# A change to a kernel

A Trainium2 kernel in Tile for eight cores. Each change is traced through the code before it is run; then its result is given, and at the end why.

## The inputs

From the reference program:

~~~python
kernel_name = 'mk_adaln_d1_jaxref_r8_9634cd'
~~~

The reference program's inputs, by name, type and shape, before any split over the cores:

~~~text
L0_attn_hidden_states: bfloat16 [4, 256, 256]
L0_attn_Wq: bfloat16 [256, 2048]
L0_attn_Wk: bfloat16 [256, 2048]
L0_attn_Wv: bfloat16 [256, 2048]
L0_attn_Wo: bfloat16 [2048, 256]
L0_ffn_w_gate: bfloat16 [1024, 256]
L0_ffn_w_up: bfloat16 [1024, 256]
L0_ffn_w_down: bfloat16 [256, 1024]
L0_c: bfloat16 [4, 256]
L0_wmod: bfloat16 [256, 1536]
~~~

## The kernel

This version passes the check below.

~~~python
import concourse.bass as bass
from concourse import mybir
from concourse.libnrt import (
    TRN2_NUM_CORES_PER_NODE,
    PhysicalAddress,
    get_dma_mask_from_physical,
    logical_to_physical_core_id,
)
BF = mybir.dt.bfloat16
F32 = mybir.dt.float32
U32 = mybir.dt.uint32
ALU = mybir.AluOpType
ACTF = mybir.ActivationFunctionType
AX = mybir.AxisListType
NEG = -1.0e30
ROOT_SCALE = 128.0 ** -0.25
EPS = 1e-5
ARMS = 4 * TRN2_NUM_CORES_PER_NODE
def input_shard_spec():
    pair = ("core_a", "core_b")
    return {
        "L0_attn_hidden_states": (pair, None, None),
        "L0_c": (pair, None),
        "L0_attn_Wq": (None, "hbm"),
        "L0_attn_Wk": (None, "hbm"),
        "L0_attn_Wv": (None, "hbm"),
        "L0_attn_Wo": ("hbm", None),
        "L0_ffn_w_gate": (pair + ("hbm",), None),
        "L0_ffn_w_up": (pair + ("hbm",), None),
        "L0_ffn_w_down": (None, pair + ("hbm",)),
    }
WARM, KEEP = 6, 4
ORDER = """Bp2 Bp3 Be2D Bp1 Be3D Bp0 Be1D Sp01 Be0A Bp5 X001 Bp6 X101 E001 Sp00 E101 Be6D Bp4 Be5A Mp X100 Be4A R01 Sp10
X000 Vp3 E100 Mr Ms N001D X110 Xo E000 Bp7 Mg Ve3A Sp02 R00 N101D N000G Gp Be7D E110 Vp2 Ge N100G X002 Sp03 X102
Ve2A Fp H3 X103 Tp00 E002 Fe Vp0 H1 E102 Te00 Vp1 E103 H5 X003 Sp12 R02 Ve0A X010 Sp11 N102G X012 Tp01 E003 X011
Fs H2 Ve1A R03 Te01 E010 N002G N103D Op00 N003D Op01 E011 X111 H7 Tp03 Oe00D Oe01A Tp02 Te03 E111 H0 Wp00 Te02
Wp01 E012 R11 H4 Op03 X112 Sp13 R10 Oe03A Op02 N110D N011G E112 N010D Wp03 X013 Tp10 Oe02A N111G R12 X113 E013
Wp02 Te10 N012G E113 Tp11 Pa Op10 N112G Te11 Oe10A R13 N013D Ps Op11 H6 N113D Tp12 Oe11A Tp13 Te12 Wp10 Te13
Wp11 Op12 Op13 Oe12A Oe13A Wp12 Rw rp Wp13 Rp D"""
def kernel(tc, ins, outs):
    nc = tc.nc
    x, c = ins["L0_attn_hidden_states"], ins["L0_c"]
    wq, wk, wv, wo = (ins["L0_attn_W" + k] for k in "qkvo")
    wg, wu, wd, wmod = ins["L0_ffn_w_gate"], ins["L0_ffn_w_up"], ins["L0_ffn_w_down"], ins["L0_wmod"]
    out = outs[0]
    PE, ACT, DVE, POOL = (mybir.EngineType.PE, mybir.EngineType.Activation, mybir.EngineType.DVE,
                          mybir.EngineType.Pool)
    with (
        tc.sbuf_pool(name="sb", bufs=1) as sb,
        tc.sbuf_pool(name="wk", bufs=8) as wkp,
        tc.psum_pool(name="ps3", bufs=3) as ps3,
        tc.psum_pool(name="ps", bufs=2) as ps,
        tc.psum_pool(name="ps1", bufs=1) as ps1,
    ):
        def psum(tag, shape, dt=F32):
            pool = {"acc": ps1, "proj": ps3}.get(tag, ps)
            return pool.tile(shape, dt, tag=tag, name=tag)
        xt = sb.tile([128, 2, 256], BF, name="xt")
        nc.sync.dma_start(out=xt[:], in_=x[:, :, :].rearrange("b (t p) d -> p (b t) d", p=128))
        cT = sb.tile([128, 2, 1], BF, name="cT")
        with nc.allow_non_contiguous_dma(reason="tiny"):
            nc.scalar.dma_start(out=cT[:], in_=c[:, :].rearrange("b (k p) -> p k b", p=128))
        nc.scalar.preload_act_table_set("natural_log_exp_and_others")
        wm = sb.tile([128, 2, 1536], BF, name="wm")
        wmv = wmod[:, :].rearrange("(k p) f -> p k f", p=128)
        wqs = sb.tile([128, 2, 1024], BF, name="wqs")
        wks = sb.tile([128, 2, 1024], BF, name="wks")
        wvs = sb.tile([128, 2, 1024], BF, name="wvs")
        wos = sb.tile([128, 8, 256], BF, name="wos")
        wgn = sb.tile([128, 256], BF, name="wgn")
        wun = sb.tile([128, 256], BF, name="wun")
        wdn = sb.tile([128, 2, 128], BF, name="wdn")
        def load_w(dst, src, hh):
            s = slice(512 * hh, 512 * hh + 512)
            nc.sync.dma_start(out=dst[:, :, s], in_=src[:, s].rearrange("(k p) f -> p k f", p=128))
        nc.sync.dma_start(out=wm[:, :, 0:512], in_=wmv[:, :, 0:512])
        load_w(wks, wk, 0)
        load_w(wqs, wq, 0)
        load_w(wvs, wv, 0)
        load_w(wks, wk, 1)
        load_w(wqs, wq, 1)
        nc.sync.dma_start(out=wm[:, :, 512:1536], in_=wmv[:, :, 512:1536])
        load_w(wvs, wv, 1)
        nc.sync.dma_start(out=wos[:], in_=wo[:, :].rearrange("(h p) f -> p h f", p=128))
        nc.sync.dma_start(out=wgn[:], in_=wg[:, :])
        nc.sync.dma_start(out=wun[:], in_=wu[:, :])
        nc.sync.dma_start(out=wdn[:], in_=wd[:, :].rearrange("(k p) f -> p k f", p=128))
        zer = sb.tile([128, 512], BF, name="zer")
        epst = sb.tile([128, 1], F32, name="epst")
        ident = sb.tile([128, 128], BF, name="ident")
        every = sb.tile([128, 8, 256], BF, name="every")
        part = sb.tile([128, 256], BF, name="part")
        recv = sb.tile([128, 8, 256], BF, name="recv")
        fin = sb.tile([128, 256], BF, name="fin")
        wmine = sb.tile([128, 768], BF, name="wmine")
        wall = sb.tile([128, 8, 768], BF, name="wall")
        st = sb.tile([128, 2, 6], F32, name="st")
        mv = sb.tile([128, 2, 2], F32, name="mv")
        rs = sb.tile([128, 2], F32, name="rs")
        xh = sb.tile([128, 2, 256], BF, name="xh")
        with tc.manual_schedule(engines={POOL}):
            nc.gpsimd.memset(ident[:].bitcast(U32), 0)
            nc.gpsimd.affine_select(out=ident[:], in_=ident[:], pattern=[[-1, 128]], compare_op=ALU.not_equal,
                                    fill=1.0, base=0, channel_multiplier=1)
            pid_p = nc.gpsimd.partition_id()
            half_p = nc.gpsimd.snap(pid_p % 2)
            nc.gpsimd.memset(every[:].rearrange("p r d -> p (r d)").bitcast(U32), 0)
        def ln_rstd(out, var, nm):
            lv = sb.tile([128, var.shape[1]], F32, name=nm)
            nc.scalar.activation(lv[:], var, ACTF.Ln, bias=epst[:])
            nc.scalar.activation(out, lv[:], ACTF.Exp, scale=-0.5)
        es = sb.tile([128, 2], F32, name="es")
        sl = sb.tile([128, 2], F32, name="sl")
        shl = sb.tile([128, 2, 2], BF, name="shl")
        def mod_matmuls(j0, n):
            mp = psum("pt", [128, n, 2])
            for j in range(n):
                for k in range(2):
                    nc.tensor.matmul(mp[:, j, :], wm[:, k, 128 * (j0 + j):128 * (j0 + j) + 128], shl[:, k, :],
                                     start=(k == 0), stop=(k == 1))
            return mp
        def modulate(dst, tps, m):
            nc.vector.tensor_scalar(dst[:, 0, :], tps[0][:], m[:, 2:3], m[:, 0:1], ALU.mult, ALU.add)
            nc.scalar.activation(dst[:, 1, :], tps[1][:], ACTF.Identity, bias=m[:, 1:2], scale=m[:, 3:4])
        with tc.collective(replica_groups=[list(range(8))], shared_outs=[wall[:], recv[:], every[:]], sems=3) as cc:
            hT = sb.tile([128, 2, 256], BF, name="hT")
            m1 = sb.tile([128, 4], F32, name="m1")
            warm = psum("s", [128, 512])
            with tc.manual_schedule(engines={PE, DVE}):
                nc.vector.memset(zer[:].bitcast(U32), 0)
                nc.vector.memset(epst[:], EPS)
                pid = nc.vector.partition_id()
                half = nc.vector.snap(pid % 2)
                half_t = nc.tensor.snap(nc.tensor.partition_id() % 2)
                own_t = nc.tensor.snap(half_t * 128)
                oth_t = nc.tensor.snap(128 - half_t * 128)
                peer = nc.vector.snap(nc.s_assert_within(
                    pid + 1 - half * 2, 0, 7,
                    skip_runtime_bounds_check_because="p^1 of a core index below 8 is below 8") * 256)
                for _ in range(WARM):
                    nc.tensor.matmul(warm[:], zer[:, 0:128], zer[:], start=True, stop=True)
                for t in range(2):
                    nc.vector.bn_stats(st[:, t, :], xt[:, t, :])
                nc.scalar.activation(es[:], cT[:, :, 0], ACTF.Exp, scale=-1.0)
                nc.vector.tensor_scalar(es[:], es[:], 1.0, None, ALU.add)
                nc.vector.bn_aggr(mv[:, 0, :], st[:, 0, :])
                nc.vector.reciprocal(es[:], es[:])
                nc.vector.bn_aggr(mv[:, 1, :], st[:, 1, :])
                ln_rstd(rs[:], mv[:, :, 1], "lv1")
                nc.vector.tensor_mul(sl[:], es[:], cT[:, :, 0])
                nc.vector.tensor_scalar(xh[:, 0, :], xt[:, 0, :], mv[:, 0, 0:1], None, ALU.subtract)
                nc.vector.tensor_copy(shl[:, :, 0], sl[:])
                nc.vector.tensor_scalar(xh[:, 1, :], xt[:, 1, :], mv[:, 1, 0:1], None, ALU.subtract)
                nc.vector.tensor_sub(shl[:, :, 1], sl[:], shl[:, :, 0])
                mp = mod_matmuls(0, 4)
                dg = sb.tile([128, 2, 128], BF, name="dg")
                for t in range(2):
                    nc.vector.tensor_scalar(dg[:, t, :], ident[:], rs[:, t:t + 1], None, ALU.mult)
                tps = []
                for k in range(2):
                    tp = psum("proj", [128, 256])
                    for t, at in ((0, oth_t), (1, own_t)):
                        nc.tensor.matmul(tp[:, bass.ds(at, 128)], xh[:, t, 128 * k:128 * k + 128], dg[:, t, :],
                                         start=True, stop=True)
                    tps.append(tp)
                nc.vector.tensor_reduce(m1[:], mp[:], AX.X, ALU.add)
                nc.vector.tensor_scalar(m1[:, 2:4], m1[:, 2:4], 1.0, None, ALU.add)
                modulate(hT, tps, m1)
            mask = sb.tile([128, 2, 256], BF, name="mask")
            maskq = sb.tile([128, 2, 256], BF, name="maskq")
            nc.gpsimd.memset(mask[:].rearrange("p a b -> p (a b)").bitcast(U32), 0)
            for t in range(2):
                m = mask[:, t, :]
                nc.gpsimd.affine_select(out=m, in_=m, pattern=[[-1, 256]], compare_op=ALU.is_ge, fill=NEG,
                                        base=31 + 128 * t, channel_multiplier=1)
                nc.gpsimd.affine_select(out=m, in_=m, pattern=[[1, 256]], compare_op=ALU.is_ge, fill=NEG,
                                        base=31 - 128 * t, channel_multiplier=-1)
                nc.gpsimd.memset(mask[:, t, 0:16], 0.0)
            nc.gpsimd.memset(mask[0:16, 0, :], 0.0)
            mflat = mask[:].rearrange("p a b -> p (a b)")
            for i in range(2):
                for j in range(2):
                    a0 = 256 * (1 - i) + 128 * (1 - j)
                    a1 = 256 * i + 128 * j
                    nc.gpsimd.tensor_copy(maskq[:, i, 128 * j:128 * j + 128],
                                          mflat[:, bass.ds(half_p * (a1 - a0) + a0, 128)])
            x_own = sb.tile([128, 256], BF, name="x_own")
            nc.gpsimd.tensor_copy(x_own[:], xt[:].rearrange("p t d -> p (t d)")[:, bass.ds(half_p * 256, 256)])
            qk = sb.tile([128, 8, 512], BF, name="qk")
            v = sb.tile([128, 2, 1024], BF, name="v")
            wog = sb.tile([128, 8, 256], BF, name="wog")
            wdg = sb.tile([128, 8, 256], BF, name="wdg")
            st_s, st_P, st_pT, st_oT = {}, {}, {}, {}
            acc = {}
            tiles = {}
            def evac(engine, dst, src, scale=None):
                if engine == "A":
                    if scale is None:
                        nc.scalar.copy(dst, src)
                    else:
                        nc.scalar.activation(dst, src, ACTF.Copy, scale=scale)
                elif scale is None:
                    nc.vector.tensor_copy(dst, src)
                else:
                    nc.vector.tensor_scalar(dst, src, scale, None, ALU.mult)
            def Bp(h):
                p = tiles["B", h] = psum("proj", [128, 512])
                cols = slice(128 * h, 128 * h + 128)
                for w, dst in ((wks, p[:, 256:512]), (wqs, p[:, 0:256])):
                    for k in range(2):
                        nc.tensor.matmul(dst, w[:, k, cols], hT[:, k, :], start=(k == 0), stop=(k == 1))
            def Be(h, engine):
                evac(engine, qk[:, h, :], tiles["B", h][:], ROOT_SCALE)
            def Vp(i):
                hh, t = divmod(i, 2)
                p = tiles["V", i] = psum("proj", [128, 512])
                for k in range(2):
                    nc.tensor.matmul(p[:], hT[:, k, 128 * t:128 * t + 128], wvs[:, k, 512 * hh:512 * hh + 512],
                                     start=(k == 0), stop=(k == 1))
            def Ve(i, engine):
                hh, t = divmod(i, 2)
                evac(engine, v[:, t, 512 * hh:512 * hh + 512], tiles["V", i][:])
            def Sp(ph, q):
                s = tiles["S", ph, q] = psum("s", [128, 2, 256])
                for j in range(2):
                    h = 2 * q + j
                    nc.tensor.matmul(s[:, j, :], qk[:, h, 128 * ph:128 * ph + 128], qk[:, h, 256:512],
                                     start=True, stop=True)
                for nm, shape, dt in (("nm", [128, 2], F32), ("sm", [128, 2], F32), ("ri", [128, 2], F32),
                                      ("P", [128, 2, 256], BF), ("Pn", [128, 2, 256], BF)):
                    tiles[nm, ph, q] = wkp.tile(shape, dt, name=nm)
            def X(j, ph, q):
                s = tiles["S", ph, q]
                nc.vector.tensor_tensor_reduce(s[:, j, :], s[:, j, :], maskq[:, ph, :], -1.0, 3.0e38,
                                               ALU.add, ALU.min, tiles["nm", ph, q][:, j:j + 1])
            def E(j, ph, q):
                nc.scalar.activation(tiles["P", ph, q][:, j, :], tiles["S", ph, q][:, j, :], ACTF.Exp,
                                     bias=tiles["nm", ph, q][:, j:j + 1], scale=-1.0,
                                     accum_out=tiles["sm", ph, q][:, j:j + 1])
            def R(ph, q):
                nc.vector.reciprocal(tiles["ri", ph, q][:], tiles["sm", ph, q][:])
            def N(j, ph, q, engine):
                P, Pn, ri = (tiles[nm, ph, q] for nm in ("P", "Pn", "ri"))
                if engine == "G":
                    nc.gpsimd.tensor_tensor(Pn[:, j, :], P[:, j, :], ri[:, j:j + 1].to_broadcast([128, 256]), ALU.mult)
                else:
                    nc.vector.tensor_scalar(Pn[:, j, :], P[:, j, :], ri[:, j:j + 1], None, ALU.mult)
            def Tp(ph, q):
                tp = tiles["T", ph, q] = psum("pt", [128, 2, 2, 128], BF)
                for j in range(2):
                    for k in range(2):
                        nc.tensor.transpose(tp[:, j, k, :], tiles["Pn", ph, q][:, j, 128 * k:128 * k + 128], ident[:])
            def Te(ph, q):
                pT = tiles["pT", ph, q] = wkp.tile([128, 2, 2, 128], BF, name="pT")
                nc.vector.tensor_copy(pT[:].bitcast(U32), tiles["T", ph, q][:].bitcast(U32))
            def Op(ph, q):
                o = tiles["O", ph, q] = psum("proj", [128, 2, 128])
                for j in range(2):
                    h = 2 * q + j
                    for k in range(2):
                        nc.tensor.matmul(o[:, j, :], v[:, k, 128 * h:128 * h + 128], tiles["pT", ph, q][:, j, k, :],
                                         start=(k == 0), stop=(k == 1))
            def Oe(ph, q, engine):
                oT = tiles["oT", ph, q] = wkp.tile([128, 2, 128], BF, name="oT")
                evac(engine, oT[:], tiles["O", ph, q][:])
            def Xo():
                acc[1] = psum("proj", [128, 1, 256])
                nc.tensor.matmul(acc[1][:, 0, :], ident[:], x_own[:], start=True, stop=False, skip_group_check=True)
            def Wp(ph, q, first=False, last=False):
                if ph == 0 and first:
                    acc[0] = psum("acc", [128, 1, 256])
                w = wog if ph else wos
                for j in range(2):
                    nc.tensor.matmul(acc[ph][:, 0, :], tiles["oT", ph, q][:, j, :], w[:, 2 * q + j, :],
                                     start=(ph == 0 and first and j == 0), stop=(last and j == 1),
                                     skip_group_check=True)
            def Pa():
                nc.vector.tensor_tensor(part[:], acc[0][:, 0, :], grow[:, 0:256], ALU.mult)
            def Ps():
                sent["part"] = cc.remote_dma_broadcast_einops(recv[:], part[:], remote_sem=cc.sems[1],
                                                              repeat="R p f -> S p R f")
            sent = {}
            msc = sb.tile([128, 4], F32, name="msc")
            grow = sb.tile([128, 512], BF, name="grow")
            gc = sb.tile([128, 2, 2, 1], BF, name="gc")
            m2 = sb.tile([128, 8], F32, name="m2")
            def Mp():
                tiles["M"] = mod_matmuls(4, 8)
            def Mr():
                nc.vector.tensor_reduce(m2[:], tiles["M"][:], AX.X, ALU.add)
            def Mg():
                g_in = m2[:].rearrange("p (a b) -> p a b", b=2)[:, 0:4:3, :]
                gt = sb.tile([128, 2, 2], F32, name="gt")
                gs = sb.tile([128, 2, 2], F32, name="gs")
                nc.vector.tensor_scalar(gt[:], g_in, 0.25, -0.25, ALU.max, ALU.add)
                nc.vector.tensor_scalar(gs[:], g_in, 0.0, 0.5, ALU.is_ge, ALU.mult)
                nc.vector.tensor_add(gt[:], gt[:], gs[:])
                nc.vector.scalar_tensor_tensor(gc[:, :, :, 0], g_in, -0.25, gt[:], ALU.min, ALU.add)
            def Ms():
                nc.gpsimd.tensor_copy(msc[:, 0:2], m2[:, 2:4])
                nc.gpsimd.tensor_scalar(msc[:, 2:4], m2[:, 4:6], 1.0, None, ALU.add)
            def Gp():
                gp = tiles["G"] = psum("pt", [128, 512])
                for i in range(4):
                    nc.tensor.matmul(gp[:, 128 * i:128 * i + 128], gc[:, i // 2, i % 2, :].to_broadcast([128, 128]),
                                     ident[:], start=True, stop=True)
            def Ge():
                nc.scalar.copy(grow[:], tiles["G"][:])
            def H(h):
                nc.gpsimd.tensor_tensor(wog[:, h, :], wos[:, h, :], grow[:, 0:256], ALU.mult)
            def Rw():
                cc.wait_inc(cc.sems[1], sent["part"], acquire=[recv[:]])
            def rp():
                tiles["rp"] = sb.tile([128, 256], BF, name="rp")
                nc.vector.tensor_copy(tiles["rp"][:], recv[:].rearrange("p r d -> p (r d)")[:, bass.ds(peer, 256)])
            def Rp(last=False):
                nc.tensor.matmul(acc[1][:, 0, :], ident[:], tiles["rp"][:], start=False, stop=last,
                                 skip_group_check=True)
            def Fp():
                tp = tiles["F"] = psum("pt", [128, 768], BF)
                for i, (src, k) in enumerate(((wgn, 0), (wgn, 1), (wun, 0), (wun, 1))):
                    nc.tensor.transpose(tp[:, 128 * i:128 * i + 128], src[:, 128 * k:128 * k + 128], ident[:])
                for k in range(2):
                    nc.tensor.transpose(tp[:, 512 + 128 * k:640 + 128 * k], wdn[:, k, :], ident[:])
            def Fe():
                nc.vector.tensor_copy(wmine[:].bitcast(U32), tiles["F"][:].bitcast(U32))
            def Fs():
                sent["w"] = cc.remote_dma_broadcast_einops(wall[:], wmine[:], remote_sem=cc.sems[0],
                                                           repeat="R p f -> S p R f")
            def D():
                cc.wait_inc(cc.sems[0], sent["w"], acquire=[wall[:]])
                for r in range(4):
                    nc.gpsimd.tensor_tensor(wdg[:, 2 * r:2 * r + 2, :], wall[:, 2 * r:2 * r + 2, 512:768],
                                            grow[:, None, 256:512].to_broadcast([128, 2, 256]), ALU.mult)
            stages = dict(Bp=Bp, Be=Be, Vp=Vp, Ve=Ve, Sp=Sp, X=X, E=E, R=R, N=N, Tp=Tp, Te=Te, Op=Op, Oe=Oe, Xo=Xo, Wp=Wp,
                          Pa=Pa, Ps=Ps, Mp=Mp, Mr=Mr, Mg=Mg, Ms=Ms, Gp=Gp, Ge=Ge, H=H, Rw=Rw, rp=rp, Rp=Rp, Fp=Fp, Fe=Fe,
                          Fs=Fs, D=D)
            order = ORDER.split()
            sums = ([i for i in order if i.startswith("Wp0")], [i for i in order if i.startswith("Wp1") or i == "Rp"])
            with tc.manual_schedule(engines={PE, POOL, DVE, ACT}):
                for item in order:
                    name = item.rstrip("ADG0123456789") or item
                    rest = item[len(name):]
                    args = [int(ch) if ch.isdigit() else ch for ch in rest]
                    kw = {}
                    if name == "Wp":
                        seq = sums[args[0]]
                        kw = dict(first=item == seq[0], last=item == seq[-1])
                    elif name == "Rp":
                        kw = dict(last=item == sums[1][-1])
                    stages[name](*args, **kw)
                x2 = acc[1]
                warm2 = psum("s", [128, 512])
                for _ in range(KEEP):
                    nc.tensor.matmul(warm2[:], zer[:, 0:128], zer[:], start=True, stop=True)
                st2 = sb.tile([128, 6], F32, name="st2")
                mv2 = sb.tile([128, 2], F32, name="mv2")
                rs2 = sb.tile([128, 1], F32, name="rs2")
                nc.vector.bn_stats(st2[:], x2[:, 0, :])
                nc.vector.bn_aggr(mv2[:], st2[:])
                ln_rstd(rs2[:], mv2[:, 1:2], "lv2")
                silu_first = sb.tile([128, 1], F32, name="silu_first")
                nc.scalar.activation(silu_first[:], rs2[:], ACTF.Silu)
                h2 = sb.tile([128, 256], BF, name="h2")
                nc.vector.tensor_scalar(h2[:], x2[:, 0, :], mv2[:, 0:1], None, ALU.subtract)
                dg2 = sb.tile([128, 128], BF, name="dg2")
                nc.vector.tensor_scalar(dg2[:], ident[:], rs2[:], None, ALU.mult)
                h2T = sb.tile([128, 2, 128], BF, name="h2T")
                tps = []
                for k in range(2):
                    tp = psum("pt", [128, 128])
                    nc.tensor.matmul(tp[:], h2[:, 128 * k:128 * k + 128], dg2[:], start=True, stop=True)
                    tps.append(tp)
                nc.tensor.matmul(warm2[:], zer[:, 0:128], zer[:], start=True, stop=True)
                for k in range(2):
                    nc.vector.tensor_scalar(h2T[:, k, :], tps[k][:], msc[:, 2 + k:3 + k], msc[:, k:k + 1],
                                            ALU.mult, ALU.add)
                gd = sb.tile([128, 8, 128], BF, name="gd")
                sgs = []
                def ffn_in(tag, q, off):
                    p = psum(tag, [128, 2, 128])
                    for i in range(2):
                        for k in range(2):
                            nc.tensor.matmul(p[:, i, :], wall[:, 2 * q + i, off + 128 * k:off + 128 * k + 128],
                                             h2T[:, k, :], start=(k == 0), stop=(k == 1))
                    return p
                def ffn_gate(q):
                    p = ffn_in("s", q, 0)
                    sg = wkp.tile([128, 2, 128], BF, name="sg")
                    nc.scalar.activation(sg[:], p[:], ACTF.Silu)
                    sgs.append(sg)
                def ffn_up(q):
                    p = ffn_in("proj" if q < 3 else "pt", q, 256)
                    nc.vector.tensor_tensor(gd[:, 2 * q:2 * q + 2, :], sgs[q][:], p[:], ALU.mult)
                for item in "g0 g1 u0 g2 u1 g3 u2 u3".split():
                    (ffn_gate if item[0] == "g" else ffn_up)(int(item[1]))
                for hb in range(8):
                    nc.tensor.matmul(x2[:, 0, :], gd[:, hb, :], wdg[:, hb, :], start=False, stop=(hb == 7),
                                     skip_group_check=True)
            nc.vector.tensor_copy(fin[:], x2[:, 0, :])
            for arm in tc.SwitchCoreId([POOL], n=ARMS):
                rank = arm.logical % 8
                src = int(arm) % TRN2_NUM_CORES_PER_NODE
                dst = logical_to_physical_core_id(arm.logical - rank, arm.node_id_4, trn_type="TRN2")
                pa = PhysicalAddress.from_phys(dst)
                engines = get_dma_mask_from_physical(src, dst)
                cc.remote_dma(every[:, rank, :], fin[:], remote_sem=cc.sems[2], pid=pa.pnc, routing_id=pa.rid,
                              dma_engine_mask=engines)
                if rank == 0:
                    total = sum(
                        bin(get_dma_mask_from_physical(
                            logical_to_physical_core_id(arm.logical + r, arm.node_id_4, trn_type="TRN2"), dst)).count("1")
                        for r in range(8))
                    cc.wait_inc(cc.sems[2], total, acquire=[every[:]])
        nc.sync.dma_start(out=out[:, :, :].flatten_outer_dims().rearrange("(r p) f -> p r f", r=8, p=128), in_=every[:])
~~~

## The check

Each version is built for the chip and then run in the instruction-level simulator with its race detector on. The run must end, and the outputs must be finite and agree with the reference within bounds. A version can fail by a data race, a semaphore race, a deadlock, NaN or inf, wrong values, a read of memory that it has not written, or a refusal by the build. The simulator fills memory that was never written with NaN and refuses most reads of bytes that still belong to an earlier tile. Tile gives a tile its slot at its first write; tiles of one tag take their slots in the order in which the code first writes them, while other ready work may be reordered; a deadlock over slots is found when the kernel is built.

## Change 1, to the kernel above

~~~diff
--- before.py
+++ after.py
@@ -30,13 +30,13 @@
         "L0_ffn_w_down": (None, pair + ("hbm",)),
     }
 WARM, KEEP = 6, 4
-ORDER = """Bp2 Bp3 Be2D Bp1 Be3D Bp0 Be1D Sp01 Be0A Bp5 X001 Bp6 X101 E001 Sp00 E101 Be6D Bp4 Be5A Mp X100 Be4A R01 Sp10
-X000 Vp3 E100 Mr Ms N001D X110 Xo E000 Bp7 Mg Ve3A Sp02 R00 N101D N000G Gp Be7D E110 Vp2 Ge N100G X002 Sp03 X102
-Ve2A Fp H3 X103 Tp00 E002 Fe Vp0 H1 E102 Te00 Vp1 E103 H5 X003 Sp12 R02 Ve0A X010 Sp11 N102G X012 Tp01 E003 X011
-Fs H2 Ve1A R03 Te01 E010 N002G N103D Op00 N003D Op01 E011 X111 H7 Tp03 Oe00D Oe01A Tp02 Te03 E111 H0 Wp00 Te02
-Wp01 E012 R11 H4 Op03 X112 Sp13 R10 Oe03A Op02 N110D N011G E112 N010D Wp03 X013 Tp10 Oe02A N111G R12 X113 E013
-Wp02 Te10 N012G E113 Tp11 Pa Op10 N112G Te11 Oe10A R13 N013D Ps Op11 H6 N113D Tp12 Oe11A Tp13 Te12 Wp10 Te13
-Wp11 Op12 Op13 Oe12A Oe13A Wp12 Rw rp Wp13 Rp D"""
+ORDER = """Bp1 Bp3 Be1A Vp0 Be3A Bp0 Ve0D Bp7 Be0D Bp6 Be7A Sp00 Be6A Xo Bp2 X100 X000 Sp03 E100 Mp X003 Be2A Vp2 Mr Ms
+X103 E003 Sp13 Mg Vp3 E103 Ve2D Gp E000 Sp10 R03 X113 Bp4 Ge N003D X010 Fp Ve3A H5 Be4D Sp01 E010 Bp5 Fe H2 E113
+Vp1 X001 H0 Be5A X101 N103D Ve1A H6 Sp02 R00 X013 Tp03 E101 X002 H7 N100D E001 X102 H1 E002 Te03 Sp12 R01 N000D
+H4 E102 Op03 X012 Tp00 Oe03A X112 N101G E012 Te00 Wp03 N001G Sp11 R02 E112 X110 Op00 N002D Fs E110 H3 N102D Tp01
+R12 X011 Tp02 Oe00A N012G Te01 E013 Wp00 R10 Te02 Op01 N112G E011 R13 N010D Op02 Oe01D N013G Tp12 Oe02A N110D
+Wp01 X111 N113G Wp02 Te12 E111 Tp10 Pa Op12 Te10 Tp13 Ps Oe12A R11 Op10 N011D N111D Wp12 Te13 Oe10A Tp11 Wp10
+Te11 Op13 Op11 Oe13D Oe11A Wp13 Wp11 Rw rp Rp D"""
 def kernel(tc, ins, outs):
     nc = tc.nc
     x, c = ins["L0_attn_hidden_states"], ins["L0_c"]
@@ -227,14 +227,15 @@
                     nc.tensor.matmul(s[:, j, :], qk[:, h, 128 * ph:128 * ph + 128], qk[:, h, 256:512],
                                      start=True, stop=True)
                 for nm, shape, dt in (("nm", [128, 2], F32), ("sm", [128, 2], F32), ("ri", [128, 2], F32),
+                                      ("neg", [128, 2, 256], F32),
                                       ("P", [128, 2, 256], BF), ("Pn", [128, 2, 256], BF)):
                     tiles[nm, ph, q] = wkp.tile(shape, dt, name=nm)
             def X(j, ph, q):
-                s = tiles["S", ph, q]
-                nc.vector.tensor_tensor_reduce(s[:, j, :], s[:, j, :], maskq[:, ph, :], -1.0, 3.0e38,
-                                               ALU.add, ALU.min, tiles["nm", ph, q][:, j:j + 1])
+                nc.vector.tensor_tensor_reduce(tiles["neg", ph, q][:, j, :], tiles["S", ph, q][:, j, :],
+                                               maskq[:, ph, :], -1.0, 3.0e38, ALU.add, ALU.min,
+                                               tiles["nm", ph, q][:, j:j + 1])
             def E(j, ph, q):
-                nc.scalar.activation(tiles["P", ph, q][:, j, :], tiles["S", ph, q][:, j, :], ACTF.Exp,
+                nc.scalar.activation(tiles["P", ph, q][:, j, :], tiles["neg", ph, q][:, j, :], ACTF.Exp,
                                      bias=tiles["nm", ph, q][:, j:j + 1], scale=-1.0,
                                      accum_out=tiles["sm", ph, q][:, j:j + 1])
             def R(ph, q):
~~~

### Trace

1. The hunks in order.
 - `ORDER`: every item is re-sequenced. This touches PSUM tags "s" (2 slots), "pt" (2), "proj" (3) and "acc" (1), and the order on PE, DVE, ACT and POOL.
 - `Sp`: a new tile `neg`, [128, 2, 256] F32, in `wkp` with 8 buffers.
 - `X`: its output moves from the PSUM tile S to `neg`.
 - `E`: its input moves from S to `neg`.

2. Space for `neg`. One tile is 2·256·4 = 2048 bytes per partition, so eight take 16 KiB. The large `sb` tiles come to about 84 KiB. The `wkp` tags P, Pn, pT (8 KiB each), oT and sg (4 KiB each) add about 33 KiB. The total, near 133 KiB, is far under the roughly 208 KiB the Trainium skill gives as usable ("SBUF — State Buffer").

3. Operands and values of `X` and `E`. `X` has one PSUM input (S), one SBUF input (`maskq`) and an SBUF fp32 output. The two-PSUM-input rule is not touched. It computes neg = −(s + mask), with `nm` as the minimum of neg. `E` computes exp(−neg + nm) = exp(s + mask − max), as before. Each `E` half j reads only the half that `X` with the same j wrote. There are eight (ph, q) pairs and eight `neg` buffers, so none is recycled. The values stand.

4. Is anything read before the item that writes it? Heads go Be1, Be3, Be0, Be7, Be6, Be2, Be4, Be5.
 - `Sp00` needs 0,1; `Sp03` and `Sp13` need 6,7; `Sp01` needs 2,3; `Sp02` needs 4,5 (`Be4D` and `Be5A` come earlier). All hold.
 - Every `E` follows its `X`. `R03` follows E003/E103; `R00` follows E100/E000; `R12` follows E012/E112; `R13` follows E113/E013; `R11` follows E011/E111.
 - Each `Tp` follows both of its `N` items, for example `N011D N111D` before `Tp11`. Each `Op` follows its `Te`, and all four `Ve` precede `Op03`.
 - H5, H2, H0, H6, H7, H1, H4, H3 are all present before `Wp12`.
 No unwritten read appears here.

5. Accumulation flags. `sums[0]` becomes Wp03, Wp00, Wp01, Wp02, so `Wp03` carries start and allocates acc[0], and `Wp02` stops before `Pa`. `sums[1]` is Wp12, Wp10, Wp13, Wp11, Rp, and `Rp` stops. `Xo` starts acc[1] before all of them. `Fs` still precedes `D`, and `Ps` precedes `Rw`. These close.

6. Slots of "proj" and "pt". In proj, B1 takes the third slot, B3 and V0 take the slots of the two `tps`, B0 follows `Be1A`, B7 follows `Be3A`, and B6 follows `Ve0D`. `Xo` takes B0's slot for good. After that two slots rotate: Op01 after `Oe03A`, Op02 after `Oe00A`, and at the end Op11 after `Oe10A`. In pt, M, G, F, T03, T00, T01, T02 and so on each find an earlier tile evacuated: Tp02 comes before `Te01` but after `Te00`. Both tags fit.

7. Slots of "s", two of them. `warm` is done after its matmuls.
 - S00 and S03 occupy the two. `Sp13` needs S00 free: X100 and X000 precede it, and `E` no longer holds S.
 - `Sp10` needs S03 free: X003 and X103 precede it. Now S13 and S10 are live.
 - Next is `Sp01`. By then only `X113` has read S13, and only `X010` has read S10.
 - The other readers are X013 and X110. X013 stands after `Sp02 R00`, and X110 after `E112`.
 So `Sp01` needs a third slot unless X013 or X110 can run first.

8. Can X013 run first? On DVE the written order is X113, N003D, X010, Be4D, Fe, X001, X101, N103D, R00, X013. X001 reads `tiles["S", 0, 1]`, which `Sp01` writes. `Sp01` waits for S13 (X013) or S10 (X110), and both stand behind X001 on DVE. In written order that is a cycle: Sp01 → X013 → X001 → Sp01. ACT offers no other release, because `E` does not read S any more.

9. Does the passing order contain the same pattern? There `Sp03` comes while S10 lacks X010 and S02 lacks X102. X102 stands before X103 on DVE, and E002 and E102 stand before E103 on ACT. S02 therefore frees without needing Sp03, and a free-pool allocator hands its slot over. Next, `Sp12` gets S03's slot after X003, E103 and E003. `Sp11` gets S10's after X010 and E010. The old list is thus feasible in strict engine order, and the new one is not. The old list gives no evidence that DVE may be reordered.

10. Does `tc.manual_schedule(engines={PE, POOL, DVE, ACT})` keep the written order? The name, and the interleaving of `ORDER` across four engines, point to the written order being the schedule. If ready work could still be hoisted on DVE, X013 depends only on S13, `maskq` and existing tiles, and would break the cycle. The lines that decide this are in the builder and not in the kernel; the uncertainty stays here.

11. Weighing. Operands, values, data order, the other tags and the remote sends close. The remaining fault is the "s" tag: three score tiles must be live at `Sp01` with two slots, and both releasing readers sit behind X001 on DVE. With the engine order kept, this is certain on every schedule and would be found at build time as a slot deadlock. A pass would need the scheduler to hoist X013. The forecast is a deadlock over the score slots.

Verdict before the run: it deadlocks (chance of passing: 27 in 100).

### Result

The version deadlocked.

~~~text
concourse.bass_interp.DeadlockException: Deadlock detected!
Tile s_396 (needed by I-397, InstMatmult from kernel.py::227) is waiting for a slot of tag 's' (without tag= or offset=, a tile's tag is its name) of pool 'ps' (bufs=2); all of that tag's slots are held by s_341, s_367.
If the tiles on a line above must be live at the same time, raise bufs= for their tag or give some of them another tag.
Core 0, ins I-398, InstMatmult from kernel.py::227 deadlocked waiting for instruction I-397, InstMatmult from kernel.py::227 to start in instruction I-398
Core 0, ins I-407, InstMatmult from kernel.py::211 deadlocked waiting for instruction I-398, InstMatmult from kernel.py::227 to start in instruction I-407
Core 0, ins I-408, InstMatmult from kernel.py::211 deadlocked waiting for instruction I-407, InstMatmult from kernel.py::211 to start in instruction I-408
Core 0, ins I-409, InstMatmult from kernel.py::211 deadlocked waiting for instruction I-408, InstMatmult from kernel.py::211 to start in instruction I-409
Core 0, ins I-415, InstMatmult from kernel.py::218 deadlocked waiting for instruction I-407, InstMatmult from kernel.py::211 to start in instruction I-415
Core 0, ins I-415, InstMatmult from kernel.py::218 deadlocked waiting for instruction I-410, InstMatmult from kernel.py::211 to start in instruction I-415
Core 0, ins I-416, InstMatmult from kernel.py::218 deadlocked waiting for instruction I-415, InstMatmult from kernel.py::218 to start in instruction I-416
Core 0, ins I-416, InstMatmult from kernel.py::218 deadlocked waiting for instruction I-407, InstMatmult from kernels/tile_own_3
~~~

## Trying a fix

Steps 7 and 8 found this. The waiting `s_396` fits the `Sp01` tile; `s_341` and `s_367`, the holders, fit the tiles of `Sp13` and `Sp10`. PSUM is full at 1+3+2·2 banks, so a third slot is no repair; `X013` has to stand before `Sp01`.

~~~diff
--- before.py
+++ after.py
@@ -32,6 +32,6 @@
 WARM, KEEP = 6, 4
 ORDER = """Bp1 Bp3 Be1A Vp0 Be3A Bp0 Ve0D Bp7 Be0D Bp6 Be7A Sp00 Be6A Xo Bp2 X100 X000 Sp03 E100 Mp X003 Be2A Vp2 Mr Ms
-X103 E003 Sp13 Mg Vp3 E103 Ve2D Gp E000 Sp10 R03 X113 Bp4 Ge N003D X010 Fp Ve3A H5 Be4D Sp01 E010 Bp5 Fe H2 E113
-Vp1 X001 H0 Be5A X101 N103D Ve1A H6 Sp02 R00 X013 Tp03 E101 X002 H7 N100D E001 X102 H1 E002 Te03 Sp12 R01 N000D
+X103 E003 Sp13 Mg Vp3 E103 Ve2D Gp E000 Sp10 R03 X113 Bp4 Ge N003D X010 Fp Ve3A H5 Be4D X013 Sp01 E010 Bp5 Fe H2 E113
+Vp1 X001 H0 Be5A X101 N103D Ve1A H6 Sp02 R00 Tp03 E101 X002 H7 N100D E001 X102 H1 E002 Te03 Sp12 R01 N000D
 H4 E102 Op03 X012 Tp00 Oe03A X112 N101G E012 Te00 Wp03 N001G Sp11 R02 E112 X110 Op00 N002D Fs E110 H3 N102D Tp01
 R12 X011 Tp02 Oe00A N012G Te01 E013 Wp00 R10 Te02 Op01 N112G E011 R13 N010D Op02 Oe01D N013G Tp12 Oe02A N110D
~~~

`X013` needs only the scores of `Sp13` and `maskq`, and it frees that slot. `Sp10` keeps the other until `X110`; `Sp01`, `Sp02`, `Sp12` and `Sp11` then take turns in the freed one, each after both `X` items of its predecessor. The "pt" and "proj" tags, recounted in strict order, fit. `neg` has eight buffers for eight pairs, so the early write recycles nothing. The remaining risk is a fault outside the slots that the build stop hid. Chance of passing: 92 in 100.

The patched version passed the check.

The run confirms that listing `X013` ahead of `Sp01` cures the slot deadlock; it passed the check and was not run on a chip. Which items hold `s_341` and `s_367` was read from the list. "`X013` has to stand before `Sp01`" is too strong: by the list, `X110` there would also free a slot, and either reader need only stand before `X001` on DVE, as `X102`, listed after `Sp03`, stood before `X103` in the passing order. The patch keeps `neg` and the rest of the new order; it gives up only the old place of `X013`, which DVE now runs before `X001`.

## Why change 1 failed

The rule comes from `bufs=2` for tag "s" and from the written order inside `tc.manual_schedule`: a tile's slot passes on only after its last access, read or write, and for at least one of the tiles that hold the slots no remaining access may itself need the waiting tile or stand, on its own engine, behind an instruction that needs the waiting tile, directly or through another engine. Before the change, `X102`, `E002` and `E102` protected `Sp03`, since they could finish without the new tile.

On a chip. The build stops while the instructions are being ordered, so no program exists and nothing reaches a chip.

The trace in hindsight. The forecast was right, and steps 7 and 8 decided it. Recounted, one number is off: in step 2 the large `sb` tiles come to about 78 KiB, not 84, so the total is nearer 127 KiB, which is still far under the limit. Step 10 rested on builder behaviour that is not printed, whether `tc.manual_schedule` keeps the written DVE order; the result settles that neither `X013` nor `X110` was hoisted ahead of `X001` here, and the patched version passed once the list itself put it there. The chance of 27 reflected that doubt. Step 11 is too narrow where it says that a pass would need `X013` to be hoisted: `X010` already stood before `X001`, so hoisting `X110` would have freed the slot of `Sp10`, as step 7 allows. Step 9 named what protects the passing order.

To carry over. When a hand-written order changes under `tc.manual_schedule`, list for each allocation of a tag the tiles still live and their remaining readers and writers. Then check that one of those tiles has no remaining reader or writer that itself needs the new tile or stands, on its own engine, behind an instruction that needs the new tile, directly or through another engine.
